# First full version: GroupNorm plus spatial self-attention in raw Bass, with split fp16 operands, hand-written semaphores across five engines and chunked prefetch of later batches

A Trainium2 kernel in raw Bass, reviewed for correctness before it was run.

## The reference

~~~python
import numpy as np
import jax
import jax.numpy as jnp
def _softmax(x, axis=-1):
    return jax.nn.softmax(x, axis=axis)
def _gelu(x):
    return jax.nn.gelu(x, approximate=True)
def _silu(x):
    return jax.nn.silu(x)
def _sigmoid(x):
    return jax.nn.sigmoid(x)
def _layernorm(x, axis=-1, eps=1e-5):
    m = jnp.mean(x, axis=axis, keepdims=True)
    v = jnp.var(x, axis=axis, keepdims=True)
    return (x - m) / jnp.sqrt(v + eps)
def _scatter_add(tgt, idx, src, axis=0):
    return tgt.at[idx].add(src)
def _segment_sum(src, seg, n):
    return jax.ops.segment_sum(src, seg, n)
kernel_name = 'mk_conv_preact_d1_conv_nchw256_61aab5'
def setup_inputs(seed: int = 0):
    np.random.seed(seed)
    _w = jnp.asarray
    def _rec_inputs():
        import jax
        import jax.numpy as jnp
        _gk = jax.random.key(seed)
        x = -0.0002928 + 1 * jax.random.normal(jax.random.fold_in(_gk, 1), (4, 256, 64, 64), jnp.float32)
        return x
    x = _rec_inputs()
    def _L0_conv_setup():
        import jax, jax.numpy as jnp
        import numpy as np
        B, C, H, W = (4, 256, 64, 64)
        CQ = C // 4
        key = jax.random.key(seed)
        k1, k2, k3, k4, k5 = jax.random.split(key, 5)
        x = jax.random.normal(k1, (B, C, H, W), dtype=jnp.float32)
        Wq = jax.random.normal(k2, (CQ, C), dtype=jnp.float32) * (1.0 / np.sqrt(C))
        Wk = jax.random.normal(k3, (CQ, C), dtype=jnp.float32) * (1.0 / np.sqrt(C))
        Wv = jax.random.normal(k4, (C, C), dtype=jnp.float32) * (1.0 / np.sqrt(C))
        gamma = jax.random.normal(k5, (1,), dtype=jnp.float32)
        return {'x': x, 'Wq': Wq, 'Wk': Wk, 'Wv': Wv, 'gamma': gamma}
    _L0_conv_all = _L0_conv_setup()
    _L0_conv_in = {k: v for k, v in _L0_conv_all.items() if k in ('Wq', 'Wk', 'Wv', 'gamma', )}
    del _L0_conv_all
    return {
        "x": x,
        "L0_conv_Wq": _L0_conv_in["Wq"],
        "L0_conv_Wk": _L0_conv_in["Wk"],
        "L0_conv_Wv": _L0_conv_in["Wv"],
        "L0_conv_gamma": _L0_conv_in["gamma"],
    }
def reference(x, L0_conv_Wq, L0_conv_Wk, L0_conv_Wv, L0_conv_gamma):
    import jax
    import jax.numpy as jnp
    def _L0_conv_ref(x, Wq, Wk, Wv, gamma):
        import jax, jax.numpy as jnp
        import numpy as np
        B, C, H, W = (4, 256, 64, 64)
        CQ = C // 4
        size = x.shape
        xf = x.reshape(size[0], size[1], -1)
        f = jnp.einsum('qc,bcn->bqn', Wq, xf)
        g = jnp.einsum('qc,bcn->bqn', Wk, xf)
        h = jnp.einsum('vc,bcn->bvn', Wv, xf)
        scores = jnp.einsum('bqn,bqm->bnm', f, g)
        beta = jax.nn.softmax(scores, axis=1)
        o = jnp.einsum('bvn,bnm->bvm', h, beta)
        out = gamma[0] * o + xf
        return out.reshape(size)
    def _gn(v, G=32, eps=1e-5):
        B_, C_, H_, W_ = v.shape
        g = v.reshape(B_, G, C_ // G, H_, W_)
        m = jnp.mean(g, axis=(2, 3, 4), keepdims=True)
        s = jnp.var(g, axis=(2, 3, 4), keepdims=True)
        return ((g - m) / jnp.sqrt(s + eps)).reshape(v.shape)
    def _ln_c(v, eps=1e-6):
        m = jnp.mean(v, axis=1, keepdims=True)
        s = jnp.var(v, axis=1, keepdims=True)
        return (v - m) / jnp.sqrt(s + eps)
    def _ln_t(v, eps=1e-5):
        m = jnp.mean(v, axis=-1, keepdims=True)
        s = jnp.var(v, axis=-1, keepdims=True)
        return (v - m) / jnp.sqrt(s + eps)
    def _to_tokens(v):
        B_, C_, H_, W_ = v.shape
        return v.reshape(B_, C_, H_ * W_).transpose(0, 2, 1)
    def _from_tokens(t, like):
        B_, C_, H_, W_ = like.shape
        return t.transpose(0, 2, 1).reshape(B_, C_, H_, W_)
    x = x + _L0_conv_ref(_gn(x), L0_conv_Wq, L0_conv_Wk, L0_conv_Wv, L0_conv_gamma)
    return x
_drawn_inputs = setup_inputs
def setup_inputs(seed=0):
    import zlib
    import numpy as np
    out = dict(_drawn_inputs(seed))
    spreads = {}
    factors = {}
    for name, (base, spread) in spreads.items():
        noise = np.random.default_rng([zlib.crc32(name.encode()), seed]).standard_normal(out[name].shape)
        drawn = base * np.exp(spread * noise) if base else spread * noise
        out[name] = jnp.asarray(drawn.astype(out[name].dtype))
    for name, factor in factors.items():
        out[name] = (out[name] * factor).astype(out[name].dtype)
    return out
~~~

## The kernel

A first version; none has passed the check yet.

The kernel computes x + gamma·attention(GN(x)) + GN(x) for four images, keeping one image's projections resident in SBUF. Each fp32 operand of the projections, scores and weighted sums is split into an fp16 high and low part, so TensorE runs these at fp16 speed with close to fp32 accuracy. Column maxima come from a cheap transposed score pass one chunk ahead and enter the scores as two extra contraction rows. Exponentials go through an eight-slot ring, while normalisation of the next image and statistics of the one after run inside the attention chunks.

~~~python
import concourse.bass as bass
from concourse import mybir
from contextlib import ExitStack
def groupnorm_attention(nc, x, wqT, wkT, wvT, gamma, out):
    f32, f16, i32 = mybir.dt.float32, mybir.dt.float16, mybir.dt.int32
    ALU, ACT, AX = mybir.AluOpType, mybir.ActivationFunctionType, mybir.AxisListType
    BATCH, C, N = x.shape
    P = 128
    H = C // P
    CQ = wqT.shape[1]
    CH = 512
    NCH = N // CH
    T = N // P
    MT = CH // P
    GRP = 4
    RING = 2 * GRP
    VW = C + 2 + C
    VL0 = C + 2
    GN = 8
    NG = 32 // GN
    PROJ = NCH + T
    EPS = 1e-5
    SHIFT = 8.0
    ROWM = 64.0
    RSQRT_GUESS = 0x5F3759DF
    COEF = 22
    assert 2 * CQ == P and C == H * P and T == 32 and NCH == 8
    xv = x.rearrange("b (h p) n -> b p h n", p=P)
    ov = out.rearrange("b (h p) n -> b p h n", p=P)
    with ExitStack() as ctx:
        def sb(name, shape, dt):
            return ctx.enter_context(nc.sbuf_tensor(name, shape, dt))
        def sem(name):
            return ctx.enter_context(nc.semaphore(name))
        F1 = sb("F1", [P, N], f16)
        F2 = sb("F2", [P, N], f16)
        G1 = sb("G1", [P, N], f16)
        G2 = sb("G2", [P, N], f16)
        FL = sb("FL", [CQ, N], f16)
        V = sb("V", [P, T * VW], f16)
        XH = sb("XH", [P, H, N], f16)
        XL = sb("XL", [P, H, N], f16)
        wqk = sb("wqk", [P, H, P], f32)
        wv = sb("wv", [P, H, C], f32)
        wqkh = sb("wqkh", [P, H, P], f16)
        wqkl = sb("wqkl", [P, H, P], f16)
        wvh = sb("wvh", [P, H, C], f16)
        wvl = sb("wvl", [P, H, C], f16)
        gam = sb("gam", [P, 1], f32)
        ident = sb("ident", [P, P], f32)
        ident16 = sb("ident16", [P, P], f16)
        PF = sb("PF", [P, RING, CH], f32)
        PH = sb("PH", [P, RING, CH], f16)
        PL = sb("PL", [P, RING, CH], f16)
        OSB = sb("OSB", [P, MT, C], f32)
        RES = sb("RES", [P, H, CH], f32)
        x0 = sb("x0", [P, H, N], f32)
        xin_norm = sb("xin_norm", [P, H, CH], f32)
        xin_stat = sb("xin_stat", [P, H, CH], f32)
        xin_res = sb("xin_res", [P, H, CH], f32)
        XNF = sb("XNF", [P, H, CH], f32)
        mx = sb("mx", [P, MT, NCH], f32)
        mxc = sb("mxc", [P, MT], f32)
        mpair = sb("mpair", [P, MT, 2], f16)
        rden = sb("rden", [P, MT], f32)
        stats = sb("stats", [P, H, NCH, 6], f32)
        mv = sb("mv", [P, H, 2], f32)
        cm = sb("cm", [P, 32], f32)
        cv = sb("cv", [P, 32], f32)
        tm = sb("tm", [P, NG, GN], f32)
        tv = sb("tv", [P, NG, GN], f32)
        gmean = sb("gmean", [P, NG], f32)
        gvar = sb("gvar", [P, NG], f32)
        gr = sb("gr", [P, NG], f32)
        gt = sb("gt", [P, NG], f32)
        bm = sb("bm", [P, NG, GN], f32)
        br = sb("br", [P, NG, GN], f32)
        nmean = sb("nmean", [P, 32], f32)
        nrstd = sb("nrstd", [P, 32], f32)
        rscale = sb("rscale", [P, H], f32)
        rbias = sb("rbias", [P, H], f32)
        O = ctx.enter_context(nc.psum_tensor("O", [P, MT, 512], f32))
        S = ctx.enter_context(nc.psum_tensor("S", [P, 2, 512], f32))
        ST = ctx.enter_context(nc.psum_tensor("ST", [P, 2, 512], f32))
        w_in = sem("w_in")
        x0_in = [sem(f"x0_in{i}") for i in range(4)]
        x1_in = sem("x1_in")
        norm_in = sem("norm_in")
        stat_in = sem("stat_in")
        res_in = sem("res_in")
        fg_moved = [sem("fg_moved0"), sem("fg_moved1")]
        out_stored = sem("out_stored")
        consts = sem("consts")
        w_split = sem("w_split")
        w_hi = sem("w_hi")
        x1_stats = sem("x1_stats")
        stats_done = sem("stats_done")
        coef_step = sem("coef_step")
        coefs_ready = sem("coefs_ready")
        xn_ready = sem("xn_ready")
        xh_ready = sem("xh_ready")
        xl_ready = sem("xl_ready")
        proj_ready = sem("proj_ready")
        proj_hi = sem("proj_hi")
        proj_bank_free = sem("proj_bank_free")
        st_ready = sem("st_ready")
        st_bank_free = sem("st_bank_free")
        max_step = sem("max_step")
        mpair_ready = sem("mpair_ready")
        mrow_psum = sem("mrow_psum")
        mrow_ready = sem("mrow_ready")
        s_ready = sem("s_ready")
        exp_done = sem("exp_done")
        pl_ready = sem("pl_ready")
        o_ready = sem("o_ready")
        rden_ready = sem("rden_ready")
        osb_ready = sem("osb_ready")
        ot_ready = sem("ot_ready")
        res_ready = sem("res_ready")
        out_ready = sem("out_ready")
        block = ctx.enter_context(nc.Block())
        ds = bass.ds
        @block.sync
        def _(sp):
            for q in range(4):
                sp.dma_start(x0[:, :, q * N // 4:(q + 1) * N // 4],
                             xv[0, :, :, q * N // 4:(q + 1) * N // 4]).then_inc(x0_in[q], 16)
            sp.dma_start(wqk[:, :, 0:CQ], wqT.rearrange("(h p) q -> p h q", p=P)).then_inc(w_in, 16)
            sp.dma_start(wqk[:, :, CQ:P], wkT.rearrange("(h p) q -> p h q", p=P)).then_inc(w_in, 16)
            sp.dma_start(wv[:, :, :], wvT.rearrange("(h p) v -> p h v", p=P)).then_inc(w_in, 16)
            sp.dma_start(gam[:, :], gamma).then_inc(w_in, 16)
            x1 = PF[:, :, :].rearrange("p r n -> p (r n)").rearrange("p (h n) -> p h n", h=H)
            for half in range(2):
                if half:
                    sp.wait_ge(x1_stats, 1)
                sp.dma_start(x1, xv[1, :, :, half * N // 2:(half + 1) * N // 2]).then_inc(x1_in, 16)
            with sp.Fori(0, BATCH) as b:
                for half in range(2):
                    sp.wait_ge(proj_bank_free, b * PROJ + 4 + 4 * (half + 1))
                    cols = slice(half * N // 2, (half + 1) * N // 2)
                    sp.dma_start(F1[CQ:P, cols], FL[:, cols]).then_inc(fg_moved[half], 16)
                    sp.dma_start(F2[CQ:P, cols], F1[0:CQ, cols]).then_inc(fg_moved[half], 16)
                    sp.dma_start(G1[0:CQ, cols], G1[CQ:P, cols]).then_inc(fg_moved[half], 16)
                with sp.Fori(0, NCH) as j:
                    c = b * NCH + j
                    col = ds(j * CH, CH)
                    sp.wait_ge(res_ready, 2 * c + 1)
                    sp.dma_start(xin_res[:, :, :], xv[b, :, :, col]).then_inc(res_in, 16)
                    sp.wait_ge(xn_ready, c + NCH)
                    sp.dma_start(xin_norm[:, :, :], xv[(b + 1) % BATCH, :, :, col]).then_inc(norm_in, 16)
                    sp.wait_ge(stats_done, c + 1)
                    sp.dma_start(xin_stat[:, :, :], xv[(b + 2) % BATCH, :, :, col]).then_inc(stat_in, 16)
                    sp.wait_ge(out_ready, 2 * c + 3)
                    sp.dma_start(ov[b, :, :, col], RES[:, :, :]).then_inc(out_stored, 16)
            sp.wait_ge(out_stored, 16 * BATCH * NCH + 1)
        @block.gpsimd
        def _(pool):
            pool.memset(F2[0:CQ, :], 0.0).then_inc(consts, 1)
            pool.memset(G2[0:CQ, :], 0.0).then_inc(consts, 1)
            pool.memset(V[:, :].rearrange("p (t w) -> p t w", w=VW)[:, :, C:C + 1], 1.0).then_inc(consts, 1)
            pool.memset(ident[:, :], 0.0).then_inc(consts, 1)
            pool.memset(ident16[:, :], 0.0).then_inc(consts, 1)
            pool.wait_ge(consts, 5)
            pool.memset(F2[0:2, :], 1.0).then_inc(consts, 1)
            pool.wait_ge(consts, 6)
            pool.memset(F2[0:1, :], ROWM).then_inc(consts, 1)
            for m in (ident, ident16):
                pool.affine_select(out=m[:, :], in_=m[:, :], compare_op=ALU.not_equal, fill=1.0,
                                   base=0, pattern=[[-1, P]], channel_multiplier=1).then_inc(consts, 1)
        @block.tensor
        def _(pe):
            mm = nc.tensor.matmul
            def transposed_scores(j, i, q, sigma, bank):
                pe.wait_ge(st_bank_free, sigma + 1)
                mm(ST[:, bank, :], G1[:, ds(j * CH + i * P, P)], F1[:, ds(q * CH, CH)],
                   start=True, stop=True).then_inc(st_ready, 1)
            def scores(j, t, bank):
                mm(S[:, bank, :], F1[:, ds(t * P, P)], G1[:, ds(j * CH, CH)], start=True, stop=False)
                mm(S[:, bank, :], F2[:, ds(t * P, P)], G2[:, ds(j * CH, CH)],
                   start=False, stop=True).then_inc(s_ready, 1)
            def weigh(t, slot, i, first=False, last=False):
                ph = PH[:, slot, i * P:(i + 1) * P]
                mm(O[:, i, 0:C + 1], ph, V[:, ds(t * VW, C + 1)], start=first, stop=False)
                mm(O[:, i, 0:C], ph, V[:, ds(t * VW + VL0, C)], start=False, stop=False)
                return mm(O[:, i, 0:C + 1], PL[:, slot, i * P:(i + 1) * P], V[:, ds(t * VW, C + 1)],
                          start=False, stop=last)
            def maxima_to_rows(c):
                pe.wait_ge(mpair_ready, c + 1)
                for i in range(MT):
                    m = mm(ST[0:2, 0, i * P:(i + 1) * P], mpair[:, i, :], ident16[:, :], start=True, stop=True)
                m.then_inc(mrow_psum, 1)
            def group(j, c, g, half, first=False, st=0):
                for k in range(GRP):
                    t = GRP * g + k
                    tau = c * T + t
                    pe.wait_ge(exp_done, tau + GRP - 1)
                    scores(j, t + GRP, k % 2)
                    pe.wait_ge(pl_ready, tau + 1)
                    for i in range(MT):
                        weigh(t, half * GRP + k, i, first=first and k == 0)
                        if st == 2 and i % 2:
                            w = 2 * k + i // 2
                            transposed_scores(j + 1, w % MT, 2 * g + w // MT,
                                              (c + 1) * T + 2 * t + i // 2, i // 2)
                        if st == 1 and i == 1:
                            transposed_scores(j + 1, k, g + 2, (c + 1) * T + RING + t, k % 2)
            def chunk(b, j, more):
                c = b * NCH + j
                pe.wait_ge(out_ready, 2 * c + 1)
                group(j, c, 0, 0, first=True, st=2 * more)
                group(j, c, 1, 1, st=2 * more)
                with pe.Fori(1, T // RING - 1) as p:
                    group(j, c, 2 * p, 0, st=1 * more)
                    group(j, c, 2 * p + 1, 1, st=1 * more)
                for k in range(GRP):
                    t = T - RING + k
                    if more and k == 2:
                        maxima_to_rows(c + 1)
                    pe.wait_ge(exp_done, c * T + t + GRP - 1)
                    scores(j, t + GRP, k % 2)
                    pe.wait_ge(pl_ready, c * T + t + 1)
                    for i in range(MT):
                        weigh(t, k, i)
                if more:
                    pe.wait_ge(mrow_ready, c + 2)
                for i in range(MT):
                    if more:
                        pe.wait_ge(exp_done, c * T + T + i - 1)
                        scores(j + 1, i, i % 2)
                    for k in range(GRP):
                        t = T - GRP + k
                        if i == 0:
                            pe.wait_ge(pl_ready, c * T + t + 1)
                        w = weigh(t, GRP + k, i, last=k == GRP - 1)
                    w.then_inc(o_ready, 1)
                for i in range(MT):
                    pe.wait_ge(osb_ready, c * MT + i + 1)
                    for h in range(H):
                        m = nc.tensor.transpose(ST[:, h, i * P:(i + 1) * P], OSB[:, i, h * P:(h + 1) * P],
                                                ident[:, :])
                m.then_inc(ot_ready, 1)
            pe.wait_ge(consts, 9)
            pe.wait_ge(w_split, 2)
            with pe.Fori(0, BATCH) as b:
                with pe.Fori(0, NCH // MT) as r:
                    for k in range(MT):
                        i = MT * r + k
                        n = ds(i * CH, CH)
                        pe.wait_ge(xl_ready, b * NCH + i + 2)
                        pe.wait_ge(proj_bank_free, b * PROJ + i + 1)
                        for h in range(H):
                            mm(O[:, k, :], wqkh[:, h, :], XH[:, h, n], start=h == 0, stop=False)
                            mm(O[:, k, :], wqkl[:, h, :], XH[:, h, n], start=False, stop=False)
                            m = mm(O[:, k, :], wqkh[:, h, :], XL[:, h, n], start=False, stop=h == H - 1)
                        m.then_inc(proj_ready, 1)
                for half in range(2):
                    with pe.Fori(half * NCH // 2, (half + 1) * NCH // 2) as r:
                        for k in range(MT):
                            i = MT * r + k
                            n = ds(i * P, P)
                            pe.wait_ge(proj_bank_free, b * PROJ + NCH + i + 1)
                            for h in range(H):
                                mm(O[:, k, 0:C], XH[:, h, n], wvh[:, h, :], start=h == 0, stop=False)
                                mm(O[:, k, 0:C], XH[:, h, n], wvl[:, h, :], start=False, stop=False)
                                m = mm(O[:, k, 0:C], XL[:, h, n], wvh[:, h, :], start=False, stop=h == H - 1)
                            m.then_inc(proj_ready, 1)
                            if k == 0:
                                pe.wait_ge(out_ready, 2 * NCH * b + 1)
                                pe.wait_ge(fg_moved[half], 48 * (b + 1))
                            transposed_scores(0, k, r, b * NCH * T + i, k % 2)
                maxima_to_rows(b * NCH)
                pe.wait_ge(mrow_ready, b * NCH + 1)
                for k in range(GRP):
                    if k >= 2:
                        pe.wait_ge(exp_done, b * NCH * T + k - 1)
                    scores(0, k, k % 2)
                with pe.Fori(0, NCH - 1) as j:
                    chunk(b, j, True)
                chunk(b, NCH - 1, False)
        @block.scalar
        def _(act):
            def exps(c, g, half, k):
                act.wait_ge(s_ready, c * T + GRP * g + k + 1)
                slot = half * GRP + k
                nc.scalar.activation(PH[:, slot, :], S[:, k % 2, :], ACT.Exp, bias=SHIFT)
                nc.scalar.activation(PF[:, slot, :], S[:, k % 2, :], ACT.Exp, bias=SHIFT).then_inc(exp_done, 1)
            def chunk(b, j, more):
                c = b * NCH + j
                for k in range(GRP):
                    exps(c, 1, 1, k)
                with act.Fori(1, T // RING - 1) as p:
                    for k in range(GRP):
                        exps(c, 2 * p, 0, k)
                    for k in range(GRP):
                        exps(c, 2 * p + 1, 1, k)
                for k in range(GRP):
                    exps(c, NCH - 2, 0, k)
                for k in range(GRP):
                    exps(c, NCH - 1, 1, k)
                    if k == 1:
                        act.wait_ge(coefs_ready, b + 2)
                        act.wait_ge(res_in, 16 * (c + 1))
                        act.wait_ge(out_stored, 16 * c + 1)
                        for h in range(H):
                            nc.scalar.activation(RES[:, h, :], xin_res[:, h, :], ACT.Identity,
                                                 scale=rscale[:, h:h + 1], bias=rbias[:, h:h + 1]).then_inc(res_ready, 1)
                    if k == 2:
                        round_piece(j, NCH + c)
                if more:
                    act.wait_ge(mrow_psum, c + 2)
                    nc.scalar.copy(G2[0:2, ds((j + 1) * CH, CH)], ST[0:2, 0, :]).then_inc(mrow_ready, 1)
                    for k in range(GRP):
                        exps(c + 1, 0, 0, k)
            def round_piece(j, n):
                act.wait_ge(xn_ready, n + 1)
                nc.scalar.copy(XH[:, :, ds(j * CH, CH)], XNF[:, :, :]).then_inc(xh_ready, 1)
            act.wait_ge(w_in, 64)
            nc.scalar.copy(wqkh[:, :, :], wqk[:, :, :])
            nc.scalar.copy(wvh[:, :, :], wv[:, :, :]).then_inc(w_hi, 1)
            with act.Fori(0, NCH) as j:
                round_piece(j, j)
            act.wait_ge(coefs_ready, 1)
            with act.Fori(0, BATCH) as b:
                with act.Fori(0, NCH // MT) as r:
                    for k in range(MT):
                        i = MT * r + k
                        n = ds(i * CH, CH)
                        act.wait_ge(proj_ready, b * PROJ + i + 1)
                        nc.scalar.copy(F1[0:CQ, n], O[0:CQ, k, :])
                        nc.scalar.copy(G1[CQ:P, n], O[CQ:P, k, :]).then_inc(proj_hi, 1)
                with act.Fori(0, T // MT) as r:
                    for k in range(MT):
                        i = MT * r + k
                        act.wait_ge(proj_ready, b * PROJ + NCH + i + 1)
                        nc.scalar.copy(V[:, ds(i * VW, C)], O[:, k, 0:C]).then_inc(proj_hi, 1)
                act.wait_ge(mrow_psum, b * NCH + 1)
                nc.scalar.copy(G2[0:2, 0:CH], ST[0:2, 0, :]).then_inc(mrow_ready, 1)
                for k in range(GRP):
                    exps(b * NCH, 0, 0, k)
                with act.Fori(0, NCH - 1) as j:
                    chunk(b, j, True)
                chunk(b, NCH - 1, False)
        @block.vector
        def _(dve):
            ve = nc.vector
            def coefficients(n):
                base = n * COEF
                done = [0]
                def step(ins):
                    done[0] += 1
                    ins.then_inc(coef_step, 1)
                    dve.wait_ge(coef_step, base + done[0])
                for h in range(H):
                    last = ve.bn_aggr(mv[:, h, :], stats[:, h, :, :].rearrange("p a b -> p (a b)"))
                step(last)
                ve.tensor_copy(cm[:, 0:H], mv[:, :, 0])
                step(ve.tensor_copy(cv[:, 0:H], mv[:, :, 1]))
                flat = "p a b -> p (a b)"
                ve.transpose(tm[:, :, :].rearrange(flat), cm[:, :])
                step(ve.transpose(tv[:, :, :].rearrange(flat), cv[:, :]))
                step(ve.tensor_reduce(gmean[:, :], tm[:, :, :], axis=AX.X, op=ALU.add))
                step(ve.tensor_scalar(gmean[:, :], gmean[:, :], 1.0 / GN, None, ALU.mult))
                spread = gmean[:, :].unsqueeze(2).to_broadcast([P, NG, GN])
                ve.tensor_copy(bm[:, :, :], spread)
                step(ve.tensor_tensor(tm[:, :, :], tm[:, :, :], spread, ALU.subtract))
                step(ve.tensor_tensor(tm[:, :, :], tm[:, :, :], tm[:, :, :], ALU.mult))
                step(ve.tensor_tensor(tv[:, :, :], tv[:, :, :], tm[:, :, :], ALU.add))
                step(ve.tensor_reduce(gvar[:, :], tv[:, :, :], axis=AX.X, op=ALU.add))
                step(ve.tensor_scalar(gvar[:, :], gvar[:, :], 1.0 / GN, EPS, ALU.mult, ALU.add))
                step(ve.tensor_scalar(gt[:, :].bitcast(i32), gvar[:, :].bitcast(i32), 1, None,
                                      ALU.logical_shift_right))
                step(ve.tensor_scalar(gr[:, :].bitcast(i32), gt[:, :].bitcast(i32), -1.0, float(RSQRT_GUESS),
                                      ALU.mult, ALU.add))
                for _ in range(3):
                    step(ve.scalar_tensor_tensor(gt[:, :], gr[:, :], -0.5, gr[:, :], ALU.mult, ALU.mult))
                    step(ve.tensor_tensor(gt[:, :], gt[:, :], gvar[:, :], ALU.mult))
                    step(ve.scalar_tensor_tensor(gr[:, :], gt[:, :], 1.5, gr[:, :], ALU.add, ALU.mult))
                ve.transpose(nmean[:, :], bm[:, :, :].rearrange(flat))
                step(ve.tensor_copy(br[:, :, :], gr[:, :].unsqueeze(2).to_broadcast([P, NG, GN])))
                assert done[0] == COEF
                ve.transpose(nrstd[:, :], br[:, :, :].rearrange(flat)).then_inc(coefs_ready, 1)
            def normalise_piece(src, n):
                dve.wait_ge(xl_ready, n + 1)
                for h in range(H):
                    last = ve.tensor_scalar(XNF[:, h, :], src(h), nmean[:, h:h + 1], nrstd[:, h:h + 1],
                                            ALU.subtract, ALU.mult)
                last.then_inc(xn_ready, 1)
            def split_piece(j, n):
                dve.wait_ge(xh_ready, n + 1)
                for h in range(H):
                    last = ve.tensor_tensor(XL[:, h, ds(j * CH, CH)], XNF[:, h, :], XH[:, h, ds(j * CH, CH)],
                                            ALU.subtract)
                last.then_inc(xl_ready, 1)
            def maxima(i, q, sigma, bank):
                dve.wait_ge(st_ready, sigma + 1)
                ve.tensor_reduce(mx[:, i, ds(q, 1)], ST[:, bank, :], axis=AX.X, op=ALU.max).then_inc(st_bank_free, 1)
            def max_pair(c):
                dve.wait_ge(st_bank_free, 2 + (c + 1) * T)
                ve.tensor_reduce(mxc[:, :], mx[:, :, :], axis=AX.X, op=ALU.max).then_inc(max_step, 1)
                dve.wait_ge(max_step, 2 * c + 1)
                ve.tensor_scalar(mpair[:, :, 0], mxc[:, :], -1.0 / ROWM, None, ALU.mult).then_inc(max_step, 1)
                dve.wait_ge(max_step, 2 * c + 2)
                ve.scalar_tensor_tensor(mpair[:, :, 1], mpair[:, :, 0], -ROWM, mxc[:, :],
                                        ALU.mult, ALU.subtract).then_inc(mpair_ready, 1)
            def low_part(c, g, half, k):
                dve.wait_ge(exp_done, c * T + GRP * g + k + 1)
                slot = half * GRP + k
                ve.tensor_tensor(PL[:, slot, :], PF[:, slot, :], PH[:, slot, :], ALU.subtract).then_inc(pl_ready, 1)
            def chunk(b, j, more):
                c = b * NCH + j
                for g in range(2):
                    for k in range(GRP):
                        w = 2 * (GRP * g + k)
                        if more:
                            maxima(w % MT, w // MT, (c + 1) * T + w, 0)
                        low_part(c, g + 1, (g + 1) % 2, k)
                        if more:
                            maxima(w % MT + 1, w // MT, (c + 1) * T + w + 1, 1)
                with dve.Fori(1, T // RING - 1) as p:
                    for half in range(2):
                        g = 2 * p + half
                        for k in range(GRP):
                            if more:
                                maxima(k, g + 2, (c + 1) * T + RING + GRP * g + k, k % 2)
                            low_part(c, g + 1, 1 - half, k)
                if more:
                    max_pair(c + 1)
                dve.wait_ge(norm_in, 16 * (c + 1))
                for k in range(GRP):
                    low_part(c, NCH - 1, 1, k)
                    if k == 0:
                        dve.wait_ge(coefs_ready, b + 2)
                        normalise_piece(lambda h: xin_norm[:, h, :], NCH + c)
                    if k == 1:
                        dve.wait_ge(stat_in, 16 * (c + 1))
                        for h in range(H):
                            last = ve.bn_stats(stats[:, h, ds(j, 1), :], xin_stat[:, h, :])
                        last.then_inc(stats_done, 1)
                    if k == 2:
                        split_piece(j, NCH + c)
                for i in range(MT):
                    if more:
                        low_part(c + 1, 0, 0, i)
                    dve.wait_ge(o_ready, c * MT + i + 1)
                    ve.reciprocal(rden[:, i:i + 1], O[:, i, C:C + 1]).then_inc(rden_ready, 1)
                    dve.wait_ge(rden_ready, c * MT + i + 1)
                    ve.tensor_scalar(OSB[:, i, :], O[:, i, 0:C], rden[:, i:i + 1], gam[:, :],
                                     ALU.mult, ALU.mult).then_inc(osb_ready, 1)
                dve.wait_ge(res_ready, 2 * c + 3)
                dve.wait_ge(ot_ready, c + 1)
                for h in range(H):
                    ve.tensor_tensor(RES[:, h, :], ST[:, h, :], RES[:, h, :], ALU.add).then_inc(out_ready, 1)
            ve.memset(cm[:, :], 0.0).then_inc(st_bank_free, 1)
            ve.memset(cv[:, :], 1.0).then_inc(st_bank_free, 1)
            for k in range(MT):
                ve.memset(mpair[:, k, :], 0.0).then_inc(proj_bank_free, 1)
            for k, credited in enumerate((xl_ready, out_ready, res_ready, out_stored)):
                ve.memset(rden[:, k:k + 1], 0.0).then_inc(credited, 1)
            for q in range(4):
                dve.wait_ge(x0_in[q], 16)
                for a in range(q * NCH // 4, (q + 1) * NCH // 4):
                    for h in range(H):
                        last = ve.bn_stats(stats[:, h, a, :], x0[:, h, a * CH:(a + 1) * CH])
            last.then_inc(stats_done, 1)
            dve.wait_ge(stats_done, 1)
            coefficients(0)
            dve.wait_ge(coefs_ready, 1)
            dve.wait_ge(w_hi, 1)
            ve.tensor_tensor(wqkl[:, :, :], wqk[:, :, :], wqkh[:, :, :], ALU.subtract).then_inc(w_split, 1)
            ve.tensor_tensor(wvl[:, :, :], wv[:, :, :], wvh[:, :, :], ALU.subtract).then_inc(w_split, 1)
            with dve.Fori(0, NCH) as j:
                normalise_piece(lambda h: x0[:, h, ds(j * CH, CH)], j)
                split_piece(j, j)
            x1 = PF[:, :, :].rearrange("p r n -> p (r n)").rearrange("p (h n) -> p h n", h=H)
            for half in range(2):
                dve.wait_ge(x1_in, 16 * (half + 1))
                for a in range(NCH // 2):
                    for h in range(H):
                        last = ve.bn_stats(stats[:, h, half * NCH // 2 + a, :], x1[:, h, a * CH:(a + 1) * CH])
                last.then_inc(x1_stats, 1)
            dve.wait_ge(x1_stats, 2)
            with dve.Fori(0, BATCH) as b:
                with dve.Fori(0, NCH // MT) as r:
                    for k in range(MT):
                        i = MT * r + k
                        n = ds(i * CH, CH)
                        dve.wait_ge(proj_hi, b * PROJ + i + 1)
                        ve.tensor_tensor(FL[:, n], O[0:CQ, k, :], F1[0:CQ, n], ALU.subtract)
                        ve.tensor_tensor(G2[CQ:P, n], O[CQ:P, k, :], G1[CQ:P, n],
                                         ALU.subtract).then_inc(proj_bank_free, 1)
                with dve.Fori(0, T // MT) as r:
                    for k in range(MT):
                        i = MT * r + k
                        dve.wait_ge(proj_hi, b * PROJ + NCH + i + 1)
                        ve.tensor_tensor(V[:, ds(i * VW + VL0, C)], O[:, k, 0:C], V[:, ds(i * VW, C)],
                                         ALU.subtract).then_inc(proj_bank_free, 1)
                        maxima(k, r, b * NCH * T + i, k % 2)
                max_pair(b * NCH)
                for k in range(GRP):
                    low_part(b * NCH, 0, 0, k)
                dve.wait_ge(stats_done, b * NCH + 1)
                ve.tensor_scalar(rscale[:, :], nrstd[:, 0:H], 1.0, None, ALU.add)
                ve.scalar_tensor_tensor(rbias[:, :], nmean[:, 0:H], -1.0, nrstd[:, 0:H], ALU.mult, ALU.mult)
                coefficients(b + 1)
                with dve.Fori(0, NCH - 1) as j:
                    chunk(b, j, True)
                chunk(b, NCH - 1, False)
def kernel(**inputs):
    import numpy as np
    import concourse.bacc as bacc
    from concourse.bass_utils import run_bass_kernel_spmd
    f32 = mybir.dt.float32
    x = np.ascontiguousarray(inputs["x"])
    b, c, hh, ww = x.shape
    arrays = {
        "x": x.reshape(b, c, hh * ww),
        "wqT": np.ascontiguousarray(np.transpose(inputs["L0_conv_Wq"])),
        "wkT": np.ascontiguousarray(np.transpose(inputs["L0_conv_Wk"])),
        "wvT": np.ascontiguousarray(np.transpose(inputs["L0_conv_Wv"])),
        "gamma": np.ascontiguousarray(np.broadcast_to(np.asarray(inputs["L0_conv_gamma"]).reshape(1, 1), (128, 1))),
    }
    nc = bacc.Bacc("TRN2", target_bir_lowering=False, num_devices=1)
    args = [nc.dram_tensor(n, a.shape, f32, kind="ExternalInput").ap() for n, a in arrays.items()]
    out = nc.dram_tensor("out", (b, c, hh * ww), f32, kind="ExternalOutput").ap()
    groupnorm_attention(nc, *args, out)
    r = run_bass_kernel_spmd(nc, [arrays], core_ids=[0])
    return r.results[0]["out"].reshape(b, c, hh, ww)
~~~

## The check

The check is the build for the chip, then a run in the instruction-level simulator with its race detector on. The run must end, and the outputs must be finite and agree with the reference within bounds. The ways it can end:

A. it passes
B. a data race: two accesses to the same memory (SBUF, PSUM or DRAM) that nothing orders, a PSUM bank conflict among them
C. a semaphore race: a wait that different increments can meet, or an increment or clear that is not ordered with a wait and can change what the wait sees
D. deadlock or hang: instructions wait on each other for ever, whether the build finds the cycle, the simulator stops, or the run times out
E. NaN or inf turns up in an output or on the way
F. wrong values: finite, but they differ from the reference by more than the check allows
G. a read of memory that was never written or still holds another tile's data, or an access out of bounds
H. the build refuses the kernel: no space, an operand or instruction that the hardware rules do not allow, or a check of the builder such as low-precision accumulation
I. the chip stops the program with an error

## The review, before the run

**Space.** SBUF adds up to about 205,300 bytes per partition, under the roughly 208 KiB usable. `O`, `S` and `ST` take 4 + 2 + 2 banks, all eight.

**S banks.** Tile t+4 reuses the bank of t+2. `pe.wait_ge(exp_done, tau + GRP - 1)` means tiles up to tau+2 are exponentiated, which is exact. At the seam, `c * T + T + i - 1` covers tile 30+i for i<2 and next-chunk tile i-2 after that.

**PH/PF/PL ring.** Tile tau overwrites the slot of tau-8. `s_ready` for tau is issued after PE finished `weigh` for tau-5, and PE had waited `pl_ready` there. ACT and DVE writes are therefore both ordered. At the seam, slots 0–3 were last read by group 6, before `scores(j + 1, 0)`.

**ST banks.** There are two credits; `sigma + 1` means maximum sigma-2 has been read. Sigma counts 16 (`st=2`) + 16 (`st=1`) = 32 per chunk, and DVE's order and parity match. The max rows reuse bank 0 after `mpair_ready`, and ACT's read closes with `mrow_ready`. Output transposes follow that. `out_ready >= 2*c+1` guards the next chunk, and `2 * NCH * b + 1` guards the next batch.

**O banks.** `proj_bank_free` has 4 credits plus 40 per batch, so `b * PROJ + i + 1` means piece i-4 is drained. The last V pieces are covered by `mpair_ready`, since `max_pair` follows DVE's V loop. `osb_ready` frees the banks for the next start. Each chain starts once per bank and accumulates in subsets of those columns; the PSUM page of the Trainium skill allows this.

**Moved halves.** SP waits for 4 or 8 drained pieces. PE waits for 48 per half and batch before reading F1/G1. The same wait, through `proj_ready` and `proj_hi`, protects FL and F1 from being rewritten during a DMA.

**Staging buffers.** `xin_res`, `xin_norm` and `xin_stat` reload only after `res_ready` 2c+1, `xn_ready` c+8 and `stats_done` c+1. RES is rewritten after `out_stored` 16c+1. x1 inside PF is read before any `exps`, because `max_pair` comes later on DVE.

**Mixed semaphores.** `res_ready` (DVE, then ACT) and `out_stored` (DVE, then DMA) have two producers. ACT's first increment follows `coefs_ready`, and SP's first store follows `out_ready`. Both are after DVE's credit, so the credit makes no wait ambiguous. `out_stored` is 1 at its first DMA, whereas the skill's DMA page advises 0; the counts still need all sixteen increments.

**Same-engine hazards.** Dependent DVE statistics go through `step`, and the count is 22. `rden`, `mxc` and XNF also have waits.

**Deadlock.** In group 7, ACT waits for `xn_ready` between tiles 30 and 31. DVE supplies it after tile 28, needing only `norm_in` and maxima already complete. PE's `maxima_to_rows` needs only groups 0–5. In the tail PE waits on ACT alone until `osb_ready`. The last chunk skips producers and consumers together.

**Numerics.** F1·G1 + F2·G2 gives hi·hi + lo·hi + hi·lo − max: 64·mpair0 + mpair1 = −max. Exponents peak near 8, so about 3,000 fits fp16. The ones column sums both PH and PL. Group variance adds the spread of channel means, and three Newton steps suffice. `rscale = rstd + 1` yields x + GN(x).

**Uninitialised reads.** F2/G2 rows 2–63 are zeroed, `cm`/`cv` are filled before the transpose, and the one pad column of V is never read. Dynamic indices end at j+1=7, q=7 and t=31.

**Least trusted.** The builder's acceptance of a few operand forms: `bias=SHIFT` as a float, the `[P,1,6]` output `stats[:, h, ds(j, 1), :]` of `bn_stats`, and `(b + 1) % BATCH` on a loop register. The ScalarE page allows an immediate bias in hardware. No ordering fault was found.

Chances: A 62, B 6, C 5, D 4, E 2, F 4, G 2, H 14, I 1.

Forecast: A

## The result

The version passed the check.

## Why

The pass covers one build and one run; no earlier try and no run with a part left out is shown. The orderings below are read from the code, and none of the altered versions described was run.

**Score banks and exponential ring.** `pe.wait_ge(exp_done, tau + GRP - 1)` precedes the scores of tile tau+4. It proves tiles through tau+2 exponentiated, and tau+2 is the previous user of that `S` bank. A count one lower would let PE overwrite a bank ACT may still read. The eight slots need no semaphore of their own: before tile tau is scored, PE has passed `pl_ready` for tau-5 and issued its `weigh`. At the seam between two chunks of a batch, tiles 1 to 3 are scored with only the groups up to 6 fully weighed, which still covers tau-8. PE works in order, so `s_ready` for tau also implies slot tau-8 is finished.

**Transposed-score banks.** Two memsets give `st_bank_free` two credits, so `pe.wait_ge(st_bank_free, sigma + 1)` proves tile sigma-2 reduced. With `more`, groups 0 and 1 issue 16 and groups 2 to 5 another 16, which is T. DVE reduces them in the same order with the same bank parity. `max_pair` waits for `2 + (c + 1) * T`. One tile left unreduced by DVE would leave that wait unmet; a third credit would let PE overwrite an unreduced bank.

**Maximum rows.** PE writes `ST[0:2, 0, ...]` only after `mpair_ready`, and waits for `mrow_ready` before scoring the next chunk. Rows 64 and 1.0 of `F2` make 64·mpair0 + mpair1 equal −max up to rounding of the second half.

**Projection and moves.** Four credits and 40 increments per batch keep PE at most four pieces ahead in `O`. The moves wait for `b * PROJ + 4 + 4 * (half + 1)`. Three DMAs share each `fg_moved` semaphore, but PE waits for all 48 of that half, and the halves have separate semaphores. One semaphore for both halves would have let second-half increments help meet a first-half wait.

**Chunk tail.** ACT holds tile 31 until `round_piece` sees `xn_ready`. DVE gives that right after tile 28. DVE's `split_piece` then needs only `xh_ready`, which ACT gives before tile 31. Later, DVE's `low_part(c + 1, 0, 0, i)` needs a next-chunk tile that PE scored before finishing bank i. Moving `normalise_piece` after tile 31 on DVE would have made a cycle: ACT waits for `xn_ready` before tile 31, while DVE waits for tile 31's `exp_done`.

**Output.** ACT rewrites `RES` after `out_stored` reaches 16c+1. DVE adds `ST` after `res_ready` 2c+3 and `ot_ready` c+1. SP stores after `out_ready` 2c+3. PE's `pe.wait_ge(out_ready, 2 * c + 1)` asks for that same count when it starts the next chunk, and so protects `ST`.

**Statistics.** `rscale` and `rbias` are taken from `nrstd` and `nmean` before `coefficients(b + 1)` replaces them. Swapping the two would give batch b its successor's normalisation in the residual.

The pass settles that the builder took the operand forms the review doubted, that the race detector raised nothing that failed the check, and that the outputs were within bounds. It does not settle which waits are strictly needed, nor how far the error lay inside the bounds.

## On a chip

No chip run is shown. `out_stored` already holds DVE's credit of 1 when the first output DMA uses it, against the DMA rule the review cites that such a semaphore be 0 at first use; whether that matters on hardware is left open by the simulator pass. This rests on that skill page and the credit line in the code.

## The review in hindsight

The forecast was right. The review reached it by counting credits and increments and following the crossed waits in group 7. The operand forms it trusted least, such as `bias=SHIFT` and the `bn_stats` slice, were accepted by the build.

One sentence is wrong in detail: "In the tail PE waits on ACT alone until `osb_ready`." For i equal to 0 the code also has `pe.wait_ge(pl_ready, c * T + t + 1)`, and `pl_ready` comes from DVE. The conclusion survives. For tile 31 DVE must first pass `split_piece`, which needs `xh_ready`; ACT gives it before tile 31, and PE has scored tile 31 before it reaches this `pl_ready` wait. That step should have been closed explicitly, since it is one of the crossed dependencies on which a deadlock would turn.

## What to carry to other kernels

In a hand-synchronised kernel, turn each wait into the last tile it proves finished, including at seams between chunks and batches, and compare that with the previous user of the bank or slot. Where two engines wait on each other inside one group, write down their program orders side by side and check every semaphore in the stretch. Where DMAs that can be in flight together share a semaphore, check that each wait asks for their full combined count and that any further DMA on that semaphore is issued only by an engine ordered after the wait or after the completion of the counted DMAs; otherwise order it so or give them separate semaphores.
